# A change to a kernel

A Trainium2 kernel in raw Bass. Each change is traced through the code before it is run; then its result is given, and at the end why.

## The inputs

From the reference program:

~~~python
kernel_name = 'mk_lm_tower_d2_tok_ids768_r4_55d991'
~~~

The reference program's inputs, by name, type and shape:

~~~text
x: int32 [32, 128]
mask_BS_i1_0: int32 [32, 128]
L0_tok_tok_w: float32 [30522, 192]
L0_tok_pos_w: float32 [128, 192]
L0_tok_type_w: float32 [2, 192]
L0_tok_gamma: float32 [192]
L0_tok_beta: float32 [192]
L0_attn_Wq: float32 [192, 192]
L0_attn_Wk: float32 [192, 192]
L0_attn_Wv: float32 [192, 192]
L0_ffn_phi: float32 [64, 16, 192]
L0_ffn_ln_g: float32 [64, 192]
L0_ffn_ln_b: float32 [64, 192]
L0_ffn_w1: float32 [64, 192, 384]
L0_ffn_b1: float32 [64, 384]
L0_ffn_w2: float32 [64, 384, 192]
L0_ffn_b2: float32 [64, 192]
L1_attn_w_qkv: float32 [576, 192]
L1_attn_w_proj: float32 [192, 192]
L1_attn_b_proj: float32 [192]
L1_ffn_router_w: float32 [192, 8]
L1_ffn_w1: float32 [8, 192, 768]
L1_ffn_b1: float32 [8, 768]
L1_ffn_w2: float32 [8, 768, 192]
L1_ffn_b2: float32 [8, 192]
~~~

## The kernel

This version passes the check below. Parts that the changes do not touch are left out, as marked.

~~~python
from contextlib import ExitStack
import concourse.bass as bass
from concourse import mybir
import numpy as np
F32 = mybir.dt.float32
F32R = mybir.dt.float32r
I32 = mybir.dt.int32
ALU = mybir.AluOpType
ACT = mybir.ActivationFunctionType
AX_X = mybir.AxisListType.X
ds = bass.ds
P = 128
NB = 32
D = 192
DR = D - P
GB = 4
# ... lines 17 to 35 left out
        last = pe.matmul(out, w, m, start=n == 0, stop=n == len(pairs) - 1, **kw)
# ... lines 37 to 40 left out
def wait_apart(eng, sem, value):
    eng.wait_ge(sem, value)
    eng.nop(nofuse=True)
# ... lines 44 to 52 left out
    def wait_apart(self):
        wait_apart(self.eng, self.sem, self.base + self.n)
# ... lines 55 to 73 left out
def tower_program(nc, ins, out):
    with ExitStack() as ctx:
# ... lines 76 to 82 left out
        T["bank"] = ctx.enter_context(nc.psum_tensor("bank", [P, 8, 512], F32))
# ... lines 84 to 88 left out
        T["xm"] = nc.dram_tensor("routed_inputs", [NE1 * CAP, TAG + D], F32, kind="Internal").ap()
# ... lines 90 to 93 left out
        with ExitStack() as c1:
# ... lines 95 to 110 left out
            with ExitStack() as c3:
# ... lines 112 to 115 left out
                with ExitStack() as c4:
                    large = ExpertLoads(Alloc(nc, c4), al, "e1", NE1, H1, T["xm"], ins["w1_1"], ins["b1_1"],
# ... lines 118 to 122 left out
class ExpertLoads:
    def __init__(self, sb_of, sem_of, name, n_exp, hid, rows, w1, b1T, w2, ln=None):
        sb = lambda n, *a: sb_of.sb(f"{name}_{n}", *a)
        sem = lambda n: sem_of.sem(f"{name}_{n}")
        self.n_exp, self.hid, self.MT = n_exp, hid, hid // P
        self.src, self.w1, self.b1T, self.w2, self.ln = rows, w1, b1T, w2, ln
        self.w1raw = [sb(f"w1raw{u}", [P, 2, hid]) for u in range(2)]
        self.w2s = [sb(f"w2_{u}", [P, self.MT, D]) for u in range(2)]
# ... lines 131 to 133 left out
        self.w1_hi_ready, self.w1_split = sem("w1_hi_ready"), sem("w1_split")
# ... lines 135 to 150 left out
        else:
            self.slots = [sb(f"slot_outputs_then_w1_part{k}", [P, NC * (D + 1)]) for k in range(2)]
            parts = [w[:, 0:2 * hid].bitcast(F32R).rearrange("p (k h) -> p k h", k=2) for w in self.slots]
# ... lines 154 to 163 left out
    def load_w1(self, sp, n, u):
        w = self.w1[ds(n, 1), :, :].rearrange("a d h -> (a d) h")
        sp.dma_start(self.w1raw[u][:, 0, :], w[0:P]).then_inc(self.w1_in[u], 16)
        sp.dma_start(self.w1raw[u][0:DR, 1, :], w[P:D]).then_inc(self.w1_in[u], 16)
        sp.dma_start(self.w1raw[u][DR:P, 1, :], w[P:D]).then_inc(self.w1_in[u], 16)
# ... lines 169 to 178 left out
    def first_stats(self, dve, u):
# ... lines 180 to 189 left out
        dve.tensor_tensor(self.ve[u][:], self.mv[u][:, :, 1], self.eps_s2[u][:], ALU.add).then_inc(self.var_ready, 1)
# ... lines 191 to 217 left out
    def first_w1_hi(self, act):
        act.wait_ge(self.w1_in[0], 48)
        act.activation(self.w1hi[0][:], self.w1raw[0][:], ACT.Copy).then_inc(self.w1_hi_ready, 1)
    def first_split(self, dve, minus_upper):
        dve.wait_ge(self.x_hi_ready, 1)
        dve.tensor_tensor(self.xlo[0][:], self.xf[:, 0, :], self.xhi[0][:, 0, :].bitcast(F32), ALU.subtract)
        dve.scalar_tensor_tensor(self.xst[0][:], self.xhi[0][:, 1, :].bitcast(F32), minus_upper[:, 0:1],
                                 self.xf[:, 1, :], ALU.mult, ALU.add).then_inc(self.x_split, 1)
        dve.wait_ge(self.w1_hi_ready, 1)
        dve.tensor_tensor(self.w1lo[0][:], self.w1raw[0][:], self.w1hi[0][:].bitcast(F32), ALU.subtract
                          ).then_inc(self.w1_split, 1)
# ... lines 229 to 233 left out
class CombineLoads:
# ... lines 235 to 242 left out
        self.rank, self.numbers = sb("rank", [P, NE1]), sb("token_numbers", [P, NB])
# ... lines 244 to 252 left out
    def sync(self, sp):
# ... lines 254 to 265 left out
        sp.dma_start(self.numbers[:], ins["numbers"]).then_inc(self.router_in, 16)
# ... lines 267 to 271 left out
    def vector(self, dve):
# ... lines 273 to 276 left out
        dve.tensor_tensor(self.Wlo[:], self.Wraw[:], self.Whi[:].bitcast(F32), ALU.subtract).then_inc(self.W_split, 1)
def tower_phase(nc, ins, T, small):
    with ExitStack() as ctx:
        al = Alloc(nc, ctx)
        sb, sem = al.sb, lambda n: al.sem(f"tower_{n}")
        bank, ident, h, half = T["bank"], T["ident"], T["h"], T["half"]
# ... lines 283 to 324 left out
        stage = sb("slot_stage", [P, 3, GB, 1 + D])
# ... lines 326 to 328 left out
        stored = T["sums_stored"]
# ... lines 330 to 358 left out
        with nc.Block() as block:
            @block.sync
            def _(sp):
# ... lines 362 to 379 left out
                def slot(t, s, e, a, x, n0, n1, n2, f):
# ... lines 381 to 385 left out
                    if n2 is not None:
                        g, c = divmod(n2, NC)
                        sp.wait_ge(stage_ready, n2 + 1)
                        sp.dma_start(T["xs"][c * P:(c + 1) * P, g * GB:(g + 1) * GB, :],
                                     stage[:, n2 % 3, :, :]).then_inc(stored[n2 % 3], 16)
                    if t == LAST and s == 2:
                        for g in range(NG - 3, NG):
                            sp.wait_ge(stored[g * NC % 3], 16 * (g * NC // 3 + 1))
# ... lines 394 to 444 left out
            def _(dve):
                st = Steps(dve, vector_steps)
                def norm_stats(g, st6, mv, ve, ready):
# ... lines 448 to 453 left out
                    dve.tensor_scalar(ve[:], mv[:, :, 1], EPS, None, ALU.add).then_inc(ready, 1)
# ... lines 455 to 463 left out
                def embed(e, s):
# ... lines 465 to 490 left out
                    if s == 4:
                        dve.wait_ge(erstd, 2 * e + 2)
                        past(dve, xT_done, 2 * e)
                        for j in range(GB):
                            last = dve.tensor_scalar(xn[:, j, 0:D], hrow(e, j), mv[:, j, 0:1], rs[:, j:j + 1],
                                                     ALU.subtract, ALU.mult)
# ... lines 497 to 500 left out
                def attn(a, s):
                    if s == 0:
                        dve.wait_ge(xT_hi_ready, a + 1)
                        past(dve, v_done, 2 * a)
                        dve.tensor_tensor(xTlo[:], xT[:, 0, :], xThi[:, 0, :].bitcast(F32), ALU.subtract)
                        dve.scalar_tensor_tensor(xTboth[:], xThi[:, 1, :].bitcast(F32), T["minus_upper"][:, 0:1],
                                                 xT[:, 1, :], ALU.mult, ALU.add).then_inc(xT_split, 1)
                    if s == 3:
                        dve.wait_ge(score_done, a + 1)
                        past(dve, exp_done, a)
                        st.link(dve.tensor_tensor(sm[:], group4(b7), T["causal"][:].unsqueeze(1)
                                                  .broadcast_to([P, GB, P]), ALU.add))
                        dve.tensor_reduce(nmx[:], sm[:], AX_X, ALU.max, negate=True).then_inc(score_max, 1)
                    if s == 7:
                        dve.wait_ge(exp_done, a + 1)
                        st.link(dve.reciprocal(rinv[:], ssum[:]))
                        for k, b in ((0, b4), (1, b7)):
                            dve.wait_ge(av_done, 2 * a + k + 1)
                            for j in range(2):
                                r = hrow(a, 2 * k + j)
                                last = dve.scalar_tensor_tensor(r, pair(b)[:, j, :], rinv[:, 2 * k + j:2 * k + j + 1],
                                                                r, ALU.mult, ALU.add)
                            last.then_inc(h_ready, 1)
                def slot_input(x, s):
# ... lines 525 to 527 left out
                    if s == 1:
# ... lines 529 to 531 left out
                        for j in range(GB):
                            last = dve.tensor_scalar(xx[:, j, 1:1 + D], hrow(x, j), xmv[:, j, 0:1], xrs[:, j:j + 1],
                                                     ALU.subtract, ALU.mult)
                        st.link(last)
                        dve.tensor_copy(xx[:, :, 1 + D:], xx[:, :, 1 + P:1 + D]).then_inc(x3_ready, 1)
                    if s == 3:
                        dve.wait_ge(x_hi_took, 2 * x + 1)
                        dve.tensor_tensor(T["x_lo"][x % 2][:], b5, T["x_hi"][x % 2][:].bitcast(F32),
                                          ALU.subtract).then_inc(x_lo_ready, 1)
                    if s == 4:
                        dve.wait_ge(x_hi_took, 2 * x + 2)
                        dve.scalar_tensor_tensor(T["x_hi_over_lo"][x % 2][:], xhi1[:].bitcast(F32),
                                                 T["minus_upper"][:, 0:1], b5, ALU.mult, ALU.add).then_inc(x_split, 1)
# ... lines 545 to 557 left out
                def phi_squared(k):
                    st.link(dve.tensor_tensor(phi_sq, T[f"phiT{k}"][:], T[f"phiT{k}"][:], ALU.mult))
                    norm = T["phi_norm"][:, k, :]
                    st.link(dve.tensor_reduce(norm, phi_sq.rearrange("d (n p) -> d p n", p=SP_E), AX_X, ALU.add))
                    dve.tensor_scalar(norm, norm, EPS_PHI, None, ALU.add).then_inc(phi_squares, 1)
                def phi_normed(k):
                    dve.wait_ge(phi_powed, k + 1)
                    phi = T[f"phiT{k}"][:].rearrange("d (n p) -> d n p", p=SP_E)
                    dve.tensor_tensor(phi, phi, T["phi_norm"][:, k:k + 1, :].broadcast_to([P, NE0, SP_E]),
                                      ALU.mult).then_inc(phi_scaled, 1)
                def phi_lo(k):
                    dve.wait_ge(phi_hi_ready, k + 1)
                    dve.tensor_tensor(T[f"phi_lo{k}"][:], T[f"phiT{k}"][:], T[f"phi_hi{k}"][:].bitcast(F32),
                                      ALU.subtract).then_inc(phi_ready, 1)
                def slot(t, s, e, a, x, n0, n1, n2, f):
# ... lines 573 to 608 left out
                    elif e is not None:
# ... lines 610 to 625 left out
                dve.memset(zero[:, :, 1:2], float(NB * P)).then_inc(zeroed, 1)
                dve.wait_ge(tables_in, 6 * 16)
                st.did(dve.tensor_tensor(T["pos0"][:], T["pos0"][:], type0[:], ALU.add))
                st.did(dve.tensor_tensor(T["dtype"][:], type1[:], type0[:], ALU.subtract))
# ... lines 630 to 633 left out
            def _(act):
# ... lines 635 to 679 left out
                def exps(n):
                    act.wait_ge(col_max, n + 1)
                    past(act, turned, n - 1)
                    for j in range(GB):
                        js = slice(j * P, (j + 1) * P)
                        last = act.activation(ls[:, n % 2, js], logits_bank(n)[:, js], ACT.Exp,
# ... lines 686 to 697 left out
                def take_sums(n):
                    act.wait_ge(sums_done, n + 1)
                    past(act, stored[n % 3], 16 * (n // 3))
                    act.activation(stage[:, n % 3, :, :].rearrange("p (k j) d -> p k j d", k=2), U,
# ... lines 702 to 729 left out
                act.activation(nm_rows[:], b5[0:NB, 0:P], ACT.Copy).then_inc(nm_rows_ready, 1)
            @block.tensor
            def _(pe):
# ... lines 733 to 752 left out
                def queries(a, k):
# ... lines 754 to 757 left out
                    c, b = ((slice(0, P), b7), (slice(P, D), b4))[k]
# ... lines 759 to 761 left out
                def scores(a):
                    pe.wait_ge(q_took, 2 * a + 2)
                    for j in range(GB):
                        c = slice(j * P, (j + 1) * P)
                        last = matmuls(pe, b7[:, c], [(qT0[:, c], xT[:, 0, c]), (qT1[:, c], xT[0:DR, 1, c])])
                    last.then_inc(score_done, 1)
                def values(a, k):
# ... lines 769 to 772 left out
                    for j in range(2):
                        js = slice((2 * k + j) * P, (2 * k + j + 1) * P)
                        last = matmuls(pe, pair((b4, b7)[k])[:, j, :], [
                            (xThi[:, 0, js], Wvhi[:, 0, :]), (xThi[:, 0, js], Wvlo[:, 0, :]), (xTlo[:, js], Wvhi[:, 0, :]),
                            (xTboth[:, js], Wvhi[:, 1, :]), (xTboth[:, js], Wvlo[:, 1, :])])
# ... lines 778 to 784 left out
                def attend(a, k):
                    pe.wait_ge(pT_took, a + 1)
                    for j in range(2):
                        js = slice((2 * k + j) * P, (2 * k + j + 1) * P)
                        last = pe.matmul(pair((b4, b7)[k])[:, j, :], pT[:, js], v[:, 2 * k + j, :],
# ... lines 790 to 802 left out
                def turn_max(f):
                    pe.wait_ge(run_max_ready, (f + 1) * (NC - 1))
                    pe.wait_ge(xT_took, 2 * min(f + 4, NG))
                    for j in range(GB):
                        js = slice(j * P, (j + 1) * P)
                        last = pe.transpose(b5[:, js], run_max[:, f % 2, js], ident[:])
                    last.then_inc(mT_done, 1)
                def logits_of(n):
# ... lines 811 to 817 left out
                    cs = slice(c * P, (c + 1) * P)
# ... lines 819 to 822 left out
                def turn_weights(n):
                    pe.wait_ge(exped, n + 1)
                    past(pe, disp_ready, n)
                    for j in range(GB):
                        js = slice(j * P, (j + 1) * P)
                        last = pe.transpose(b1[:, js], ls[:, n % 2, js], ident[:])
# ... lines 829 to 872 left out
                pe.transpose(b5[0:NB, 0:P], T["nm"][:], ident[:]).then_inc(nm_turned, 1)
                keep_busy(pe, T, bank[:, 6, :], 4)
        return al
def past(eng, sem, value, wait=None):
    if not isinstance(value, int) or value > 0:
        if wait:
            wait(eng, sem, value)
        else:
            eng.wait_ge(sem, value)
def expert_phase(nc, T, name, L, dst, b2, act_fn, sem_of, routed_to=None, then=None):
    n_exp, hid, MT, src, ln = L.n_exp, L.hid, L.MT, L.src, L.ln
    turns = n_exp // 2
    routed = routed_to is not None
    halves = 2 if routed else 1
    with ExitStack() as ctx:
        sb = lambda n, *a: Alloc(nc, ctx).sb(f"{name}_{n}", *a)
        sem = lambda n: sem_of.sem(f"{name}_{n}")
        bank, ident = T["bank"], T["ident"]
# ... lines 891 to 896 left out
        w1raw, w2s, b1s = L.w1raw, L.w2s, L.b1s
        if routed:
            w1hi, w1lo = L.w1hi, L.w1lo
        else:
            w1hi = [L.w1hi[0], sb("w1hi1", [P, 2, hid], F32R)]
            w1lo = [L.w1lo[0], sb("w1lo1", [P, 2, hid], F32R)]
        b2s = [sb(f"b2_{u}", [P, D]) for u in range(2)]
        stage = [sb(f"stage{u}", [P, 4, D]) for u in range(2)]
        ysum = [sb(f"ysum{u}", [P, 4, D]) for u in range(2)] if routed else stage
        xf, xhi, xlo, xst = L.xf, L.xhi, L.xlo, L.xst
        if routed:
# ... lines 908 to 910 left out
        hf, loaded = sb("h_full", [P, MT, 512]), sb("table_loaded", [P, 1])
        rows_in, w1_in, w2_in, small_in = L.rows_in, L.w1_in, L.w2_in, L.small_in
        b2_in, stored = [sem(f"b2_in{u}") for u in range(2)], [sem(f"stored{u}") for u in range(2)]
        w1_hi_ready, w1_split = L.w1_hi_ready, L.w1_split
        act_steps = sem("act_steps")
        w1_done, w2_done = sem("w1_product"), sem("w2_product")
        acted, y_added = sem("acted"), sem("y_added")
        lo_sign = T["minus_upper"]
        if routed:
            tags = [sb(f"tags{u}", [P, 4, TAG]) for u in range(2)]
            numbers = [sb(f"token_numbers{u}", [P, 4, 1], I32) for u in range(2)]
            tags_in, gated = [sem(f"tags_in{u}") for u in range(2)], sem("gated")
        def f32(ap):
# ... lines 924 to 929 stand in the diff
            turn(0)
            with eng.Fori(1, turns - 2) as i:
                turn(i)
            turn(turns - 2)
            turn(turns - 1)
        with nc.Block() as block:
            @block.sync
            def _(sp):
# ... lines 938 to 944 left out
                def load_w1(n, u):
                    past(sp, w1_split, n - 1)
                    L.load_w1(sp, n, u)
                def load_w2(n, u):
                    past(sp, w2_done, halves * (n - 1))
                    L.load_w2(sp, n, u)
                def turn(i):
                    for u in range(2):
                        n = i * 2 + u
                        if ln is not None and (not isinstance(n, int) or n + 4 < n_exp):
                            load_rows(n + 4, u)
                        if not isinstance(n, int) or n + 3 < n_exp:
                            load_w1(n + 3, 1 - u)
                        if ln is None and (not isinstance(n, int) or n + 4 < n_exp):
                            load_rows(n + 4, u)
                        if not isinstance(n, int) or n + 2 < n_exp:
# ... lines 961 to 963 left out
                load_rows(3, 1)
                if not routed:
                    for k in range(3):
                        sp.wait_ge(T["sums_stored"][k], 16 * ((NG * NC + 2 - k) // 3))
                    sp.wait_ge(T["xm_filled"], 16 * NE1 * CAP // (4 * P))
# ... lines 969 to 974 stand in the diff
                    def turn(i):
                        for u in range(2):
                            n = i * 2 + u
                            pool.wait_ge(var_ready, n + 1)
                            past(pool, normed, n - 1)
                            pool.tensor_tensor(rs[u][:], ve[u][:], half[:], ALU.pow).then_inc(rstd_ready, 1)
                    with pool.Fori(1, turns - 1) as i:
                        turn(i)
                    turn(turns - 1)
            if routed:
                @block.gpsimd
                def _(pool):
                    def turn(i):
# ... lines 988 to 994 stand in the diff
                                    out_offset=bass.IndirectOffsetOnAxis(ap=numbers[u][:, j, :], axis=0),
# ... lines 996 to 1003 stand in the diff
                    if ln is not None:
                        pe.wait_ge(normed, n + 1)
                    else:
                        pe.wait_ge(rows_in[u], 32 * (n // 2 + 1) if isinstance(n, int) else (n - u) * 16 + 32)
                    past(pe, x_taken, 2 * n)
# ... lines 1009 to 1013 left out
                def turn(i):
                    for u in range(2):
                        n = i * 2 + u
                        pe.wait_ge(x_split, n + 1)
                        pe.wait_ge(w1_split, n + 1)
                        for m in range(MT):
                            past(pe, acted, n * MT + m - 1)
                            ms = slice(m * P, (m + 1) * P)
                            matmuls(pe, hbank(u, m), [
                                (w1hi[u][:, 0, ms], xhi[u][:, 0, :]), (w1lo[u][:, 0, ms], xhi[u][:, 0, :]),
                                (w1hi[u][:, 0, ms], xlo[u][:]), (w1hi[u][:, 1, ms], xst[u][:]),
                                (w1lo[u][:, 1, ms], xst[u][:])]).then_inc(w1_done, 1)
                        rows_last = not routed and isinstance(n, int) and n == 0
# ... lines 1027 to 1041 stand in the diff
                if routed:
                    idle_bank = bank[:, 7, :]
                    keep_busy(pe, T, idle_bank, 4)
                    turn_rows(0, 0)
                    keep_busy(pe, T, idle_bank, 4)
                    turn_rows(1, 1)
                each_pair(pe, turn)
                if not routed:
                    keep_busy(pe, T, hbank(0, 0), 20)
            @block.scalar
            def _(act):
                def load_b2(n, u):
                    act.dma_start(b2s[u][:], b2[ds(n, 1), :].rearrange("a d -> (a d)").partition_broadcast(P)
                                  ).then_inc(b2_in[u], 16)
                def load_tags(n, u):
                    past(act, gated, 2 * (n - 1))
                    act.dma_start(tags[u][:], src[ds(n * 512, 512), 0:TAG].rearrange("(p j) d -> p j d", j=4)
                                  ).then_inc(tags_in[u], 16)
                def w1_hi(n, u, i):
                    act.wait_ge(w1_in[u], 48 * (i + 1))
                    past(act, w1_done, (n - 1) * MT)
                    act.activation(w1hi[u][:], w1raw[u][:], ACT.Copy).then_inc(w1_hi_ready, 1)
                def take_x(n, u):
# ... lines 1065 to 1071 left out
                                                  bias=lnb[:, k, ds(n, 1)], scale=lng[:, k, ds(n, 1)])
                        last.then_inc(x_taken, 1)
                    act.wait_ge(x_taken, 2 * n + 2)
                    past(act, w1_done, (n - 1) * MT)
                    act.activation(xhi[u][:], xf[:], ACT.Copy).then_inc(x_hi_ready, 1)
# ... lines 1077 to 1086 stand in the diff
                                      stage[u][:]).then_inc(stored[u], 16)
                def turn(i):
                    for u in range(2):
# ... lines 1090 to 1102 stand in the diff
                        if not isinstance(n, int) or n + 2 < n_exp:
                            take_x(n + 2, u)
                load_b2(0, 0)
                act.activation(loaded[:], T["half"][:, 0:1], act_fn)
                if routed:
# ... lines 1108 to 1111 left out
                send(n_exp - 1, 1)
                if then is not None:
                    then.scalar(act)
                if not routed:
                    for u in range(2):
                        act.wait_ge(stored[u], 16 * turns)
            @block.vector
            def _(dve):
                def split_x(n, u):
                    dve.wait_ge(x_hi_ready, n + 1)
                    dve.tensor_tensor(xlo[u][:], xf[:, 0, :], f32(xhi[u][:, 0, :]), ALU.subtract)
                    dve.scalar_tensor_tensor(xst[u][:], f32(xhi[u][:, 1, :]), lo_sign[:, 0:1], xf[:, 1, :],
                                             ALU.mult, ALU.add).then_inc(x_split, 1)
                def w1_lo(n, u):
                    dve.wait_ge(w1_hi_ready, n + 1)
                    dve.tensor_tensor(w1lo[u][:], w1raw[u][:], f32(w1hi[u][:]), ALU.subtract).then_inc(w1_split, 1)
                def slot_stats(n, u):
                    wait_apart(dve, rows_in[u], 16 * (n // 2 + 1) if isinstance(n, int) else (n - u) * 8 + 16)
# ... lines 1130 to 1133 left out
                    st.did(dve.scalar_tensor_tensor(eps_s2[u][:], s, EPS, s, ALU.mult, ALU.mult))
# ... lines 1135 to 1138 left out
                    dve.tensor_tensor(ve[u][:], mv[u][:, :, 1], eps_s2[u][:], ALU.add).then_inc(var_ready, 1)
                def slot_norm(n, u):
                    dve.wait_ge(rstd_ready, n + 1)
                    past(dve, turned, 2 * (n - 1))
                    for j in range(4):
                        last = dve.tensor_scalar(rows[u][:, j, 0:D], sums[u][:, j, 1:], mv[u][:, j, 0:1],
                                                 rs[u][:, j:j + 1], ALU.subtract, ALU.mult)
                    Steps(dve, norm_steps, n, 1).link(last)
                    dve.tensor_copy(rows[u][:, :, D:], rows[u][:, :, P:D]).then_inc(normed, 1)
                def turn(i):
                    for u in range(2):
                        n = i * 2 + u
                        if not isinstance(n, int) or n + 1 < n_exp:
                            split_x(n + 1, 1 - u)
                        if not isinstance(n, int) or (2 if routed else 1) <= n + 1 < n_exp:
                            w1_lo(n + 1, 1 - u)
                        if ln is not None and isinstance(n, int) and n == 0:
                            slot_stats(2, 0)
                            slot_norm(2, 0)
                        if ln is not None and (not isinstance(n, int) or n + 3 < n_exp):
                            slot_stats(n + 3, 1 - u)
                            slot_norm(n + 3, 1 - u)
                        if routed and (not isinstance(n, int) or n > 0):
                            gate(n - 1, 1 - u, i - 1 + u)
                        dve.wait_ge(b2_in[u], 16 * (i + 1))
# ... lines 1164 to 1169 stand in the diff
                            dve.tensor_tensor(y_out[:, part], y_in[:, part], b2s[u][:].unsqueeze(1).unsqueeze(1)
                                              .broadcast_to([P, 2 // halves, 2, D]), ALU.add).then_inc(y_added, 1)
                def gate(n, u, i):
                    dve.wait_ge(tags_in[u], 16 * (i + 1))
                    dve.tensor_copy(numbers[u][:], tags[u][:, :, 1:2])
                    for k in range(2):
                        js = slice(2 * k, 2 * k + 2)
                        dve.wait_ge(act_steps, 2 * n + k + 1)
                        dve.tensor_tensor(ysum[u][:, js, :], stage[u][:, js, :],
                                          tags[u][:, js, 0:1].broadcast_to([P, 2, D]), ALU.mult).then_inc(gated, 1)
# ... lines 1180 to 1187 stand in the diff
    with ExitStack() as ctx:
        al = Alloc(nc, ctx)
        sb, sem = al.sb, sem_of.sem
        bank, ident, h, half = T["bank"], T["ident"], T["h"], T["half"]
        lg, nmb, cT, Whi, Wlo = early.lg, early.nmb, early.cT, early.Whi, early.Wlo
        cos, sin, rank, numbers = early.cos, early.sin, early.rank, early.numbers
        ysb = [w[:].rearrange("p (c d) -> p c d", c=NC) for w in large.slots]
# ... lines 1195 to 1225 left out
        scattered = [sem(f"scattered{k}") for k in range(3)]
        S = {n: sem(n) for n in (
            "ones_set", "padded", "pool_tables", "router_cleared", "Y_done",
            "h2_ready", "ln4_var", "ln4_rstd", "ln5_var", "ln5_rstd", "x4_ready", "x4T_done", "x4_hi_ready", "x4_split",
            "qk_done", "v_done", "v_took", "rope_ready", "qkT_done", "qk_took",
            "S_done", "head_max", "S_exp", "pT_done", "pT_took", "o_ready", "einv_ready", "head_out_done", "einvT_done", "einvT_took",
            "p_done", "h3_ready", "x5_ready", "x5T_done", "x5T_took", "router_done", "logits_read",
            "router_exped", "chosen", "counted", "counts_read", "placed", "numbered")}
        S.update(W_split=early.W_split, C_ready=early.C_ready, C_exp=early.C_exp)
# ... lines 1235 to 1239 left out
        NPAIR = NB // 2
        def each_turn(turn):
            def batch(b):
                return b if 0 <= b < NB else None
            def pair(first_turn, t):
                k, odd = divmod(t - first_turn, 2)
                return k if odd == 0 and 0 <= k < NPAIR else None
            for t in range(NB + 6):
                turn(t, t % 2, batch(t + 1), batch(t), batch(t - 1), batch(t - 2), batch(t - 3),
                     pair(5, t), pair(6, t), pair(7, t))
        def bank7_free(eng, a, r, z):
            eng.wait_ge(S["S_exp"], 4 * (NB if a is None else a + 1))
            past(eng, S["counts_read"], r if r is not None else z)
            past(eng, S["logits_read"], r if r is not None else z + 1)
        with nc.Block() as block:
            @block.sync
            def _(sp):
# ... lines 1257 to 1264 left out
                def turn(t, u, n, y, q, a, p, r, z, w):
                    if t + 1 < NB:
                        load_outputs(t + 1)
                    if t + 2 < NB:
                        load_logits(t + 2)
                    if t == NB - 4:
                        large.load_first_weights(sp)
                    if 0 <= t - 4 < NB:
# ... lines 1273 to 1275 left out
                for k in range(3):
                    sp.wait_ge(scattered[k], 32 * ((NPAIR + 2 - k) // 3))
                large.load_rows(sp, 0, 0)
                sp.wait_ge(out_stored, 16 * NB)
            @block.gpsimd
            def _(pool):
# ... lines 1282 to 1290 left out
                def turn(t, u, n, y, q, a, p, r, z, w):
                    if w is not None:
                        pool.wait_ge(S["placed"], w + 1)
                        pool.wait_ge(S["numbered"], w + 1)
                        for j in range(2):
                            pool.indirect_dma_start(
                                out=T["xm"], out_offset=bass.IndirectOffsetOnAxis(ap=to_i[w % 3][:, j:j + 1], axis=0),
                                in_=x5[w % 3][:, j, :], in_offset=None, bounds_check=NE1 * CAP - 1,
                                oob_is_err=False).then_inc(scattered[w % 3], 16)
# ... lines 1300 to 1307 left out
                        pool.affine_select(out=upto[:], in_=upto[:], compare_op=ALU.is_ge, fill=0.0, base=0,
                                           pattern=[[1, P]], channel_multiplier=-1).then_inc(S["pool_tables"], 1)
                    if z is not None:
                        if z == 0:
                            pool.wait_ge(router_in, 64)
                        past(pool, scattered[z % 3], 32 * (z // 3))
# ... lines 1314 to 1321 stand in the diff
                    matmuls(pe, o, [
                        (x4hi[:, 0:P], Whi[:, 0, c]), (x4hi[:, 0:P], Wlo[:, 0, c]), (x4lo[:], Whi[:, 0, c]),
                        (x4both[:], Whi[:, 1, c]), (x4both[:], Wlo[:, 1, c])]).then_inc(S[done], 1)
                def turn(t, u, n, y, q, a, p, r, z, w):
                    if t >= NB + 2:
# ... lines 1327 to 1339 left out
                    if q is not None:
# ... lines 1341 to 1345 left out
                        heads_of(bank[:, 2, 0:2 * D], slice(0, 2 * D), "qk_done")
# ... lines 1347 to 1399 left out
                    if q is not None:
                        past(pe, S["v_took"], q)
                        heads_of(bank[:, 3, 0:D], slice(2 * D, 3 * D), "v_done")
# ... lines 1403 to 1409 left out
                        for g in range(3):
                            gs = slice(g * P, (g + 1) * P)
                            for s in range(4):
                                rows = slice(32 * s, 32 * s + HD)
# ... lines 1414 to 1417 left out
                    if a is not None:
                        past(pe, S["qk_took"], min(t, NB))
# ... lines 1420 to 1426 left out
                        if t > NB:
# ... lines 1428 to 1438 left out
            def _(act):
# ... lines 1440 to 1443 left out
                def turn(t, u, n, y, q, a, p, r, z, w):
# ... lines 1445 to 1488 left out
                    if t in (NB + 2, NB + 3):
                        k = t - NB - 2
                        act.wait_ge(large.w1_in[k], 48)
                        act.activation(large.w1hi[k][:], large.w1raw[k][:], ACT.Copy).then_inc(large.w1_hi_ready, 1)
# ... lines 1493 to 1496 left out
                for k in range(3):
                    act.wait_ge(scattered[k], 32 * ((NPAIR + 2 - k) // 3))
                large.load_rows(act, 1, 1)
            @block.vector
            def _(dve):
                st = Steps(dve, steps)
                def less_max(b):
                    dve.wait_ge(lg_in[b % 2], 32 * (b // 2 + 1))
                    dve.tensor_tensor(lg[b % 2][:], lg[b % 2][:], nmb[b % 2][:].unsqueeze(1)
                                      .broadcast_to([P, NC, P]), ALU.add).then_inc(S["C_ready"], 1)
                def read_logits(r):
# ... lines 1508 to 1510 left out
                    dve.tensor_tensor(lx[:], router_out, nlm[:].unsqueeze(2).broadcast_to([P, 2, NE1]), ALU.add
                                      ).then_inc(S["logits_read"], 1)
                def read_counts(z):
                    dve.wait_ge(S["counted"], z + 1)
                    st.did(dve.tensor_tensor(so_far[:, 0, :], so_far[:, 1, :], onehot[:, 1, :], ALU.add))
                    st.link(dve.tensor_tensor(over[:], counts_out, limit[:].unsqueeze(1).broadcast_to([P, 2, NE1]),
                                              ALU.is_ge))
                    dve.scalar_tensor_tensor(rows8[:], over[:], float(NE1 * CAP), counts_out, ALU.mult, ALU.add
# ... lines 1519 to 1525 left out
                def turn(t, u, n, y, q, a, p, r, z, w):
# ... lines 1527 to 1533 left out
                    if w is not None:
                        past(dve, scattered[w % 3], 32 * (w // 3))
                        dve.wait_ge(S["counts_read"], w + 1)
                        st.did(dve.tensor_tensor(rows8[:], rows8[:], onehot, ALU.mult))
                        dve.wait_ge(S["router_exped"], w + 1)
                        part = st.mark(dve.tensor_reduce(lsum[:], lex[:], AX_X, ALU.add))
                    if z is not None:
                        dve.wait_ge(S["logits_read"], z + 1)
                        choice = st.mark(dve.scalar_tensor_tensor(ranked[:], lx[:], 0.0, rank[:].unsqueeze(1)
                                                                  .broadcast_to([P, 2, NE1]), ALU.is_equal, ALU.mult))
                    if p is not None:
# ... lines 1545 to 1547 left out
                        dve.tensor_tensor(oT[:], head_out, einvT[:], ALU.mult).then_inc(S["o_ready"], 1)
                    if w is not None:
                        dve.wait_ge(steps, part)
                        part = st.mark(dve.tensor_reduce(row_f[:], rows8[:], AX_X, ALU.add))
# ... lines 1552 to 1567 left out
                    if z is not None:
                        dve.wait_ge(steps, choice)
                        dve.tensor_tensor(so_far[:, 1, :], so_far[:, 0, :], onehot[:, 0, :], ALU.add
                                          ).then_inc(S["chosen"], 1)
                    if y is not None:
                        dve.wait_ge(steps, inverse)
                        dve.scalar_tensor_tensor(h[:, y, :], bank[:, 0, 0:D], cinv[:, 0:1], h[:, y, :],
                                                 ALU.mult, ALU.add).then_inc(S["h2_ready"], 1)
                    if q is not None:
# ... lines 1577 to 1584 left out
                        st.did(dve.tensor_tensor(straight[:], src, cos[:], ALU.mult))
# ... lines 1586 to 1588 left out
                    if q is not None:
                        st.did(dve.tensor_tensor(cp[:, :, 0:1], pairs[:, :, 1:2], sp_[:, :, 0:1], ALU.mult))
# ... lines 1591 to 1593 left out
                    if q is not None:
                        turned = st.mark(dve.tensor_tensor(cp[:, :, 1:2], pairs[:, :, 0:1], sp_[:, :, 1:2], ALU.mult))
                    if y is not None:
                        dve.wait_ge(steps, stats4)
                        dve.tensor_scalar(ve[:, 0:1], mv[:, 0, 1:2], EPS, None, ALU.add).then_inc(S["ln4_var"], 1)
                    if p is not None:
                        dve.wait_ge(S["p_done"], p + 1)
                        dve.tensor_tensor(h[:, p, :], projected, h[:, p, :], ALU.add).then_inc(S["h3_ready"], 1)
                    if q is not None:
                        dve.wait_ge(steps, turned)
                        past(dve, S["qkT_done"], q)
                        dve.tensor_tensor(qk[:, :, 0:HD], straight[:].rearrange("p (a d) -> p a d", d=HD),
                                          crossed[:].rearrange("p (a d) -> p a d", d=HD), ALU.add
# ... lines 1607 to 1613 left out
                    if y is not None:
                        dve.wait_ge(S["ln4_rstd"], y + 1)
                        past(dve, S["x4T_done"], y)
                        dve.tensor_scalar(x4[:, 0:D], h[:, y, :], mv[:, 0, 0:1], rs[:, 0:1], ALU.subtract, ALU.mult)
                        dve.tensor_scalar(x4[:, D:], h[:, y, P:D], mv[:, 0, 0:1], rs[:, 0:1], ALU.subtract, ALU.mult
# ... lines 1619 to 1626 left out
                    if p is not None:
                        dve.wait_ge(steps, stats5)
                        dve.tensor_scalar(ve[:, 1:2], mv[:, 1, 1:2], EPS, None, ALU.add).then_inc(S["ln5_var"], 1)
# ... lines 1630 to 1633 left out
                    if y is not None:
                        dve.wait_ge(S["x4_hi_ready"], y + 1)
                        past(dve, S["v_done"], y)
                        dve.tensor_tensor(x4lo[:], x4T[:, 0:P], x4hi[:, 0:P].bitcast(F32), ALU.subtract)
                        dve.scalar_tensor_tensor(x4both[:], x4hi[:, P:2 * P].bitcast(F32), T["minus_upper"][:, 0:1],
                                                 x4T[:, P:2 * P], ALU.mult, ALU.add).then_inc(S["x4_split"], 1)
                    if p is not None:
                        dve.wait_ge(S["ln5_rstd"], p + 1)
# ... lines 1642 to 1652 stand in the diff
                dve.wait_ge(S["ones_set"], 4)
                for u in range(2):
                    dve.memset(vs[u][:, 8, HD:HD + 1], 1.0)
                st.did(dve.memset(so_far_wide[:], 0.0))
                dve.wait_ge(router_in, 64)
                dve.tensor_scalar(limit[:], rank[:], float(NE1 + 1), -float(CAP), ALU.subtract, ALU.mult)
                st.wait()
                st.did(dve.tensor_scalar(so_far[0:1, 0, :], rank[0:1, :], float(NE1), -float(CAP), ALU.subtract,
# ... lines 1661 to 1666 stand in the diff
    a = {k: np.asarray(v) for k, v in inputs.items()}
    return {
        "ids": np.ascontiguousarray(a["x"].T), "mask": np.ascontiguousarray(a["mask_BS_i1_0"].T),
        "tok": a["L0_tok_tok_w"], "pos": a["L0_tok_pos_w"], "type": a["L0_tok_type_w"],
        "gamma": a["L0_tok_gamma"], "beta": a["L0_tok_beta"],
# ... lines 1672 to 1676 left out
        "numbers": np.ascontiguousarray(np.arange(NB * P, dtype=np.float32).reshape(NB, P).T),
# ... lines 1678 to 1699 left out
def kernel(**inputs):
# ... lines 1701 to 1704 left out
    ins = {n: nc.dram_tensor(f"in_{n}", v.shape, mybir.dt.from_np(v.dtype), kind="ExternalInput").ap()
           for n, v in arrays.items()}
    out = nc.dram_tensor("out", (NB, P, D), F32, kind="ExternalOutput").ap()
# ... lines 1708 to 1710 left out
~~~

## The check

Each version is built for the chip and then run in the instruction-level simulator with its race detector on. The run must end, and the outputs must be finite and agree with the reference within bounds. A version can fail by a data race, a semaphore race, a deadlock, NaN or inf, wrong values, a read of memory that it has not written, or a refusal by the build. The simulator fills memory that was never written with NaN and refuses most reads of bytes that still belong to an earlier tile.

## Change 1, to the kernel above

~~~diff
--- before.py
+++ after.py
@@ -924,6 +924,10 @@
             return ap.bitcast(F32)
         def hbank(u, m):
             return bank[:, 2 + (u * MT + m) % 2, :]
+        def in_quarters(n):
+            return routed and isinstance(n, int) and n == n_exp - 1
+        def quarter(j):
+            return bank[:, 4 + j, 0:D]
         def ybank(u):
             return bank[:, 4 + 2 * u:6 + 2 * u, 0:2 * D]
         def each_pair(eng, turn):
@@ -969,6 +973,9 @@
                 each_pair(sp, turn)
                 if then is not None:
                     then.sync(sp)
+                if routed:
+                    for u in range(2):
+                        sp.wait_ge(stored[u], 64 * turns)
             if ln is not None:
                 @block.gpsimd
                 def _(pool):
@@ -988,7 +995,9 @@
                         for u in range(2):
                             n = i * 2 + u
                             for j in range(4):
-                                if j % 2 == 0:
+                                if in_quarters(n):
+                                    wait_apart(pool, gated, 2 * n + j + 1)
+                                elif j % 2 == 0:
                                     wait_apart(pool, gated, 2 * n + j // 2 + 1)
                                 pool.indirect_dma_start(
                                     out=routed_to,
@@ -996,8 +1005,6 @@
                                     in_=ysum[u][:, j, :], in_offset=None, bounds_check=NB * P - 1,
                                     oob_is_err=False, compute_op=ALU.add).then_inc(stored[u], 16)
                     each_pair(pool, turn)
-                    for u in range(2):
-                        pool.wait_ge(stored[u], 64 * turns)
             @block.tensor
             def _(pe):
                 def turn_rows(n, u):
@@ -1027,15 +1034,15 @@
                         if not rows_last and (not isinstance(n, int) or n + 2 < n_exp):
                             turn_rows(n + 2, u)
                         pe.wait_ge(w2_in[u], 16 * (i + 1))
-                        past(pe, y_added, halves * (n - 1))
+                        past(pe, y_added, halves * (n if in_quarters(n) else n - 1))
                         for j in range(4):
                             js = slice(j * P, (j + 1) * P)
+                            y = quarter(j) if in_quarters(n) else ybank(u)[:, j // 2, (j % 2) * D:(j % 2 + 1) * D]
                             for k in range(MT):
                                 if j == 0:
                                     pe.wait_ge(acted, n * MT + k + 1)
-                                last = pe.matmul(ybank(u)[:, j // 2, (j % 2) * D:(j % 2 + 1) * D], hf[:, k, js],
-                                                 w2s[u][:, k, :], start=k == 0, stop=k == MT - 1)
-                            if (j + 1) % (4 // halves) == 0:
+                                last = pe.matmul(y, hf[:, k, js], w2s[u][:, k, :], start=k == 0, stop=k == MT - 1)
+                            if in_quarters(n) or (j + 1) % (4 // halves) == 0:
                                 last.then_inc(w2_done, 1)
                         if rows_last:
                             turn_rows(n + 2, u)
@@ -1077,10 +1084,11 @@
                 def send(n, u):
                     if routed:
                         past(act, gated, 2 * (n - 1))
-                        for k in range(2):
+                        parts = 4 if in_quarters(n) else 2
+                        for k in range(parts):
+                            js = slice(k * 4 // parts, (k + 1) * 4 // parts)
                             act.wait_ge(y_added, 2 * n + k + 1)
-                            act.activation(stage[u][:, 2 * k:2 * k + 2, :], ysum[u][:, 2 * k:2 * k + 2, :], act_fn
-                                           ).then_inc(act_steps, 1)
+                            act.activation(stage[u][:, js, :], ysum[u][:, js, :], act_fn).then_inc(act_steps, 1)
                     else:
                         act.wait_ge(y_added, n + 1)
                         act.dma_start(dst[ds(n * 512, 512), :].rearrange("(p j) d -> p j d", j=4),
@@ -1090,13 +1098,17 @@
                         n = i * 2 + u
                         if not isinstance(n, int) or (2 if routed else 1) <= n + 1 < n_exp:
                             w1_hi(n + 1, 1 - u, i + u)
+                        if in_quarters(n):
+                            load_tags(n, u)
+                            send(n - 1, 1 - u)
                         for m in range(MT):
                             act.wait_ge(w1_done, n * MT + m + 1)
                             act.activation(hf[:, m, :], hbank(u, m), act_fn,
                                            bias=b1s[:, m, ds(n, 1)]).then_inc(acted, 1)
-                            if m == (1 if routed else MT - 1) and (not isinstance(n, int) or n > 0):
+                            if m == (1 if routed else MT - 1) and not in_quarters(n) and (
+                                    not isinstance(n, int) or n > 0):
                                 send(n - 1, 1 - u)
-                        if routed:
+                        if routed and not in_quarters(n):
                             load_tags(n, u)
                         if not isinstance(n, int) or n + 1 < n_exp:
                             load_b2(n + 1, 1 - u)
@@ -1164,6 +1176,17 @@
                         past(dve, stored[u], (64 if routed else 16) * i)
                         y_out = ysum[u][:].rearrange("p (a c) d -> p a c d", a=2)
                         y_in = ybank(u).rearrange("p a (c d) -> p a c d", c=2)
+                        if in_quarters(n):
+                            dve.wait_ge(tags_in[u], 16 * (i + 1))
+                            dve.tensor_copy(numbers[u][:], tags[u][:, :, 1:2])
+                            for j in range(4):
+                                dve.wait_ge(w2_done, 2 * n + j + 1)
+                                dve.tensor_tensor(ysum[u][:, j, :], quarter(j), b2s[u][:], ALU.add
+                                                  ).then_inc(y_added, 1)
+                                dve.wait_ge(act_steps, 2 * n + j + 1)
+                                dve.tensor_scalar(ysum[u][:, j, :], stage[u][:, j, :], tags[u][:, j, 0:1], None, ALU.mult
+                                                  ).then_inc(gated, 1)
+                            continue
                         for k in range(halves):
                             part = slice(k * (2 // halves), (k + 1) * (2 // halves))
                             dve.wait_ge(w2_done, halves * n + k + 1)
@@ -1180,8 +1203,6 @@
                 if routed:
                     split_x(0, 0)
                 each_pair(dve, turn)
-                if routed:
-                    gate(n_exp - 1, 1, turns - 1)
                 if then is not None:
                     then.vector(dve)
 def combine_phase(nc, ins, T, out, early, large, sem_of):
@@ -1314,8 +1335,6 @@
                         pool.tensor_copy(x5[z % 3][:, :, 1:2], numbers[:, 2 * z:2 * z + 2].unsqueeze(2)
                                          ).then_inc(S["numbered"], 1)
                 each_turn(turn)
-                for k in range(3):
-                    pool.wait_ge(scattered[k], 32 * ((NPAIR + 2 - k) // 3))
             @block.tensor
             def _(pe):
                 def heads_of(o, c, done):
@@ -1642,11 +1661,6 @@
                         past(dve, scattered[p // 2 % 3], 32 * (p // 6))
                         dve.tensor_scalar(x5[p // 2 % 3][:, p % 2, TAG:], h[:, p, :], mv[:, 1, 0:1], rs[:, 1:2],
                                           ALU.subtract, ALU.mult).then_inc(S["x5_ready"], 1)
-                    if t in (NB + 3, NB + 4):
-                        k = t - NB - 3
-                        dve.wait_ge(large.w1_hi_ready, k + 1)
-                        dve.tensor_tensor(large.w1lo[k][:], large.w1raw[k][:], large.w1hi[k][:].bitcast(F32),
-                                          ALU.subtract).then_inc(large.w1_split, 1)
                 dve.memset(rw0[:], 0.0)
                 dve.memset(rw1[:], 0.0).then_inc(S["router_cleared"], 1)
                 dve.memset(onehot_wide[:], 0.0)
@@ -1661,6 +1675,10 @@
                                          ALU.mult))
                 st.wait()
                 each_turn(turn)
+                for k in range(2):
+                    dve.wait_ge(large.w1_hi_ready, k + 1)
+                    dve.tensor_tensor(large.w1lo[k][:], large.w1raw[k][:], large.w1hi[k][:].bitcast(F32),
+                                      ALU.subtract).then_inc(large.w1_split, 1)
 def hidden_bias(b):
     return np.ascontiguousarray(b.reshape(b.shape[0], -1, P).transpose(2, 1, 0))
 def host_layout(inputs):
~~~

### Trace

1. The hunks in order.
 - Helpers: `in_quarters(n)` is true only for the routed phase's static last expert. `quarter(j)` is bank 4+j, columns 0:192.
 - Sync engine: gains the final `stored[u]` waits of 64*turns.
 - GpSimd: waits `gated` per j for the last expert and loses its final `stored` waits.
 - PE: last expert waits `y_added` at 2n, writes banks 4..7 and increments `w2_done` four times.
 - ACT `send`: four parts for the last expert. ACT turn: `load_tags` and `send(n-1)` move ahead of the hidden activations.
 - DVE: new last-expert branch on `ysum`, `stage`, `tags`, `numbers`. The trailing `gate` is removed.
 - Combine: GpSimd's final `scattered` waits are removed, and the `w1lo` splits move after `each_turn`.

2. Which trips take the branch? `each_pair` gives `turn(0)`, a Fori, `turn(turns - 2)`, `turn(turns - 1)`. In the Fori n stays below `n_exp - 1`, so the test is false there. Let N = n_exp-1: it is odd, u = 1, i = turns-1, reached only in the last static turn. For the non-routed phase the helper is false and `halves` is 1, so every formula there is the old one.

3. Do the `w2_done` counts agree? Experts 0..N-1 give 2 each, so 2N before the last, and then 2N+1..2N+4. DVE waits `2 * n + j + 1`. The sync engine's `load_w2` waits at most 2(N-1), below the changed part. They agree.

4. Can PE overwrite banks 4..7 too early? Expert N-1 (u=0) used banks 4 and 5; expert N-2 used 6 and 7. `past(pe, y_added, halves * n)` requires 2N, so DVE has finished reading both. The old threshold by itself does not cover the reads of banks 4 and 5; the new one does. Hidden products use banks 2 and 3, and no `turn_rows(n + 2, u)` runs for N. `keep_busy` on bank 7 precedes the turns on the same engine.

5. Do PE and DVE meet in one bank? DVE reads bank 4+j after `w2_done` 2N+j+1, carried by the last matmul of that j. PE is then in bank 5+j or later. The Trainium skill's PSUM page counts collisions per bank and quadrant; the banks differ. Each quarter starts its own group with `start=k == 0` in its own bank, so no other group's bits are cleared.

6. ACT order in the last turn. `load_tags(N,1)` waits `gated` 2(N-1), supplied by `gate(N-2)` in DVE's turn N-1, which needs `send(N-2)` from ACT's turn N-1. That is earlier work. It also means that the old `tags[1]` has been read for both halves and for the `numbers` copy. `send(N-1,0)` waits `y_added` 2(N-1)+1 and +2. DVE produces these in turn N-1 after `w2_done`, and PE needs only `acted` of N-1, already issued by ACT. Could PE stall meanwhile? It can run the first two hidden products of N, then waits `acted`. ACT frees itself without needing those products. No cycle.

7. `hf` is a single buffer. ACT writes it for N after `w1_done` N*MT+m+1. PE issues that product after the second matmuls of N-1, and the TensorE page says matmuls complete in program order. So the old `hf` has been read.

8. DVE in turn N first runs `gate(N-1,0)`: it needs `act_steps` 2N-1 and 2N, from the moved `send`. It raises `gated` to 2N. Next come `b2_in[1]` at 16*turns, loaded in ACT's previous turn, and `past(dve, stored[u], 64*(turns-1))`, meaning all four scatters of N-2 have finished reading `ysum[1]` and `numbers[1]`. Only then is `numbers[1]` rewritten, after `tags_in[1]` at 16*turns. The index buffer is safe.

9. The ping-pong by quarter. For j=0: DVE writes `ysum[1][:,0]`, `y_added` 2N+1. ACT has ended `each_pair` and is in `send(N,1)`: `gated` 2(N-1) frees `stage[1]`, it waits `y_added` 2N+1, writes `stage[1][:,0:1]`, `act_steps` 2N+1. DVE waits exactly that, writes the product to `ysum[1][:,0]`, `gated` 2N+1. For j=3 all four counters stand at 2N+4. Slices for parts=4 are 0:1, 1:2, 2:3, 3:4; for parts=2 they are 0:2 and 2:4. ACT's read precedes the DVE overwrite through `act_steps`.

10. GpSimd waits `gated` 2N+j+1 before sending `ysum[1][:, j, :]`. Are `numbers` complete then? The copy lies on DVE before the increment-bearing instruction, and DVE is strict FIFO; it also waits on PE and ACT in between. DVE later writes other j slices only. Accumulating writes have the same targets and operation as before; no new order was relied on.

11. Operands. `tensor_scalar(..., tags[u][:, j, 0:1], None, ALU.mult)` takes a [P,1] fp32 scalar and all else in SBUF. The addition has one PSUM input, `quarter(j)`, and `b2s[u][:]` of [128,192]; shapes agree. `continue` stands in the `for u` loop, skipping only the old halves loop. The removed final `gate` is replaced by the branch's `numbers` copy and four products.

12. Moved finals. The sync engine waits both `stored` at 64*turns: turns experts per parity, four scatters of 16 each, so the total is exact. In combine, NPAIR=16 gives counts 6, 5, 5; the sync engine and ACT still wait 32 times those before leaving. No DMA source is released unfinished, provided the block joins its engines, on which the phase structure already depends.

13. The late `w1lo` splits: `w1_hi_ready` reaches 1 and 2 from ACT at t=NB+2 and NB+3, so DVE's waits are met. `w1lo` or `w1hi` shares bytes with `slots`, but a later write is only farther from the old readers. Could `large.load_rows` now overlap the split? Formerly the last scatter, at t=NB+5, came after the split; that order is gone. `load_rows` targets row buffers, whereas the split touches `w1raw`, `w1hi` and `w1lo`. The lines with the remaining aliasing and destinations are left out; nothing printed joins them. PE of the next phase waits `w1_split`, and no printed combine line waits for it.

14. Weighing: every new counter matches, and no cycle was found. The riskiest access is PE's write of banks 4 and 5 just after expert N-1, closed by `past(pe, y_added, halves * (n if in_quarters(n) else n - 1))`. The small remainder is unseen aliasing around the moved split. The forecast is that it passes.

Verdict before the run: it passes the check (chance of passing: 88 in 100).

### Result

The version passed the check. It also gave the right result on a Trainium2 chip.

## Why change 1 passed

A near version failed with a data race:

~~~text
PsumBankConflict: PSUM bank conflict (core 0): DVE READ(bank) and the earlier PE WRITE(bank) both use PSUM bank 6, partitions 0-31, and nothing orders them: the earlier instruction is PE instruction #6590 and engine DVE is only synchronized with PE instructions through #6584.
Prior Instruction I-14439 :  PE Matmult out=[dt.float32@bank_set+3264:[[4096, 128], [1, 192]]] in=[dt.float32@e1_w2_1_set+960:[[1152, 128], [1, 192]], dt.float32@e1_h_full_set+2688:[[3072, 128], [1, 128]]] start_tensor_calc=False stop_tensor_calc=True tile_size=(128, 128) tile_position=(0, 0)  update:S[e1_w2_product]++1
[cut]
~~~

From that version to this one:

~~~diff
--- before.py
+++ after.py
@@ -927,4 +927,6 @@
         def in_quarters(n):
             return routed and isinstance(n, int) and n == n_exp - 1
+        def quarter(j):
+            return bank[:, 4 + j, 0:D]
         def ybank(u):
             return bank[:, 4 + 2 * u:6 + 2 * u, 0:2 * D]
@@ -1033,12 +1035,12 @@
                             turn_rows(n + 2, u)
                         pe.wait_ge(w2_in[u], 16 * (i + 1))
-                        past(pe, y_added, halves * (n - 1))
+                        past(pe, y_added, halves * (n if in_quarters(n) else n - 1))
                         for j in range(4):
                             js = slice(j * P, (j + 1) * P)
+                            y = quarter(j) if in_quarters(n) else ybank(u)[:, j // 2, (j % 2) * D:(j % 2 + 1) * D]
                             for k in range(MT):
                                 if j == 0:
                                     pe.wait_ge(acted, n * MT + k + 1)
-                                last = pe.matmul(ybank(u)[:, j // 2, (j % 2) * D:(j % 2 + 1) * D], hf[:, k, js],
-                                                 w2s[u][:, k, :], start=k == 0, stop=k == MT - 1)
+                                last = pe.matmul(y, hf[:, k, js], w2s[u][:, k, :], start=k == 0, stop=k == MT - 1)
                             if in_quarters(n) or (j + 1) % (4 // halves) == 0:
                                 last.then_inc(w2_done, 1)
@@ -1180,5 +1182,5 @@
                             for j in range(4):
                                 dve.wait_ge(w2_done, 2 * n + j + 1)
-                                dve.tensor_tensor(ysum[u][:, j, :], y_in[:, j // 2, j % 2, :], b2s[u][:], ALU.add
+                                dve.tensor_tensor(ysum[u][:, j, :], quarter(j), b2s[u][:], ALU.add
                                                   ).then_inc(y_added, 1)
                                 dve.wait_ge(act_steps, 2 * n + j + 1)
~~~

The easiest place to break was the last routed expert's second product. It now signals `w2_done` after every j, so DVE reads one quarter while PE writes the next.

The near version signalled just as often but still wrote `ybank(u)[:, j // 2, ...]`. With u=1, j=0 and j=1 share bank 6. The message fits. `bank_set+3264` is 6*512+192, the second quarter's columns. `e1_h_full_set+2688` is 5*512+128, so k=5 and j=1. DVE was synchronized through #6584, and #6590 is six matmuls later. The rows of 3072 elements give MT=6, so #6584 is likely the last matmul of j=0. The DVE instruction is not numbered; it is likely the j=0 addition.

The new version returns `bank[:, 4 + j, 0:D]`, and both PE and DVE use it. PE at j+1 is in another bank. The rule is in the message and on the Trainium skill's PSUM page: two engines must not use one bank and quadrant unordered, even at disjoint columns.

Quarters 0 and 1 take banks 4 and 5, which expert n-1 used. `past(pe, y_added, halves * (n if in_quarters(n) else n - 1))` makes PE wait until DVE has read them. Keeping the old threshold there was not run.

The trace in hindsight. Step 5 decided it: DVE reads bank 4+j only after that quarter's last matmul, while PE has moved to another bank. The near version lacked exactly this: its PE stayed in bank 6 for j=1. Step 4 closes the separate reuse of banks 4 and 5, which step 14 ranked as riskiest; no run tested that wait alone. Recounted and correct are 2N+1 to 2N+4 on the four counters, 64*(turns-1) on `stored[1]`, 6, 5 and 5 for `scattered`, and t=NB+5 for the last scatter. Step 13 rested partly on left-out lines about aliasing and the destinations of `load_rows`. The pass settles that doubt for the simulator, and the chip gave the right result. Step 12 leaned on the block joining its engines, which no printed line shows.

To carry over. When a matmul result is handed over in smaller parts, check that the part being read and the part being written next do not use one PSUM bank and quadrant unordered, and that every newly borrowed bank has been drained by its previous reader.
